# A change to a kernel

A Trainium2 kernel in raw Bass. Each change is traced through the code before it is run; then its result is given, and at the end why.

## The inputs

From the reference program:

~~~python
kernel_name = 'mk_prb_d1_jaxref_r8_05ca56'
~~~

The reference program's inputs, by name, type and shape:

~~~text
L0_attn_x: float32 [16, 256, 128]
L0_attn_conv_w: float32 [128, 1, 4]
L0_attn_conv_b: float32 [128]
L0_attn_W_r: float32 [128, 128]
L0_attn_b_r: float32 [128]
L0_attn_W_i: float32 [128, 128]
L0_attn_b_i: float32 [128]
L0_attn_log_a: float32 [128]
L0_attn_W_out: float32 [128, 128]
L0_attn_gamma: float32 [128]
L0_ffn_Wr: float32 [128, 8]
L0_ffn_W1: float32 [8, 128, 512]
L0_ffn_W2: float32 [8, 512, 128]
~~~

## The kernel

This version passes the check below. Parts that the changes do not touch are left out, as marked.

~~~python
from contextlib import ExitStack
import concourse.bass as bass
from concourse import mybir
F32 = mybir.dt.float32
I32 = mybir.dt.int32
F16 = mybir.dt.float16
F32R = mybir.dt.float32r
ALU = mybir.AluOpType
ACT = mybir.ActivationFunctionType
AX_X = mybir.AxisListType.X
P = 128
B, L, D = 16, 256, 128
T = B * L
E, F = 8, 512
CAP = T // E
C = 4
TC = T // C
SC = TC // L
NH = 8
HT = T // NH
NT = T // P
KF = F // P
WW = F + KF * D
ST = CAP // P
NS = E * ST
TAPS = 4
# ... lines 27 to 30 left out
ROUTER = 0
WR_T, WI_T, WO_T = E, E + D, E + 2 * D
CONV_W = E + 3 * D
CONV_B, BIAS_R, BIAS_I, LOG_A = (CONV_W + TAPS + i for i in range(4))
NPAR = LOG_A + 1
def rglru_moe_kernel(nc, x, params, gamma, weights, xn_rows, y_rows, out):
    x_rows = x.rearrange("b l d -> (b l) d")
    out_rows = out.rearrange("b l d -> (b l) d")
    def tile_rows(dram, t0, nt):
        return dram[t0 * P:(t0 + nt) * P, :].rearrange("(t p) d -> p t d", p=P)
    def own_rows(dram, t0, nt):
        return dram[0:T, :].rearrange("(p t) d -> p t d", t=NT)[:, t0:t0 + nt, :]
    def tiles(buf, t0, nt):
        return buf[:, t0 * D:(t0 + nt) * D].rearrange("p (t d) -> p t d", d=D)
    with ExitStack() as ctx:
        def sb(name, shape, dt=F32):
            return ctx.enter_context(nc.sbuf_tensor(name, shape, dt))
        def psum(name):
# ... lines 49 to 54 stand in the diff
        w_split = sb("w_split", [P, 4, 2, F], F32R)
        x_tok = sb("x_tok", [P, NT * D])
        xn_tok = sb("xn_tok", [P, NT * D])
        xnT = sb("xnT", [P, T])
        xc = sb("xc", [P, T])
        dec = sb("dec", [P, T])
        inp = sb("inp", [P, T])
        sca = sb("sca", [P, T])
        h_sb = sb("h_sb", [P, KF * CAP])
        xg_hi = sb("xg_hi", [P, CAP], F32R)
        xg_lo = sb("xg_lo", [P, CAP], F32R)
        ident = sb("ident", [P, P])
        centre = sb("centre", [P, P])
        w_router = sb("w_router", [P, P])
# ... lines 69 to 75 stand in the diff
        first_rows = sb("first_rows", [P, 1], I32)
# ... lines 77 to 83 stand in the diff
        std = sb("std", [P, NT])
        rstd = sb("rstd", [P, NT])
        nmr = sb("nmr", [P, NT])
        half_b = sb("half_b", [P, 2])
        lna = sb("lna", [P, 8])
        top = sb("top", [P, NT])
# ... lines 90 to 98 stand in the diff
        lo16 = sb("lo16", [P, NT], F16)
        in_block = sb("in_block", [P, ST, NT], F16)
        hi_val = sb("hi_val", [P, E, ST, NT], F16)
        empty = sb("empty", [P, E, ST])
        dump = sb("dump", [P, E, ST])
        idx_in = sb("idx_in", [P, NS], I32)
# ... lines 105 to 110 left out
        values = inp[:, T // 2:T].bitcast(F16).rearrange("p (v t) -> p v t", t=NT)
        low_eq = h_sb[:, :].bitcast(F16).rearrange("p (v t) -> p v t", t=NT)
        zeros = sca[:, 0:TC]
        gathered = xn_tok
# ... lines 115 to 117 left out
        bank = [psum(f"bank{i}") for i in range(8)]
        tp = [bank[0], bank[1]]
        conv_bank = [bank[2], bank[3]]
        xn_bank = [bank[4], bank[5], bank[0], bank[1]]
        centred = bank[7][:, 0:P]
        gate = [bank[4], bank[5]]
# ... lines 124 to 132 stand in the diff
        def w_hi(e):
            return w_split[:, e % 4, 0, :]
        def w_lo(e):
            return w_split[:, e % 4, 1, :]
        def tile_of(e, s):
            if e == E - 1 and s >= 1:
                return hbank[s - 1][:, 0:D]
# ... lines 140 to 146 stand in the diff
        par_in = sem("par_in")
        gam_in = sem("gam_in")
        w_in = [sem(f"w_in{e}") for e in range(E)]
        zeroed = sem("zeroed")
        zero_out = sem("zero_out")
        xn_out = sem("xn_out")
        eps_done = sem("eps_done")
# ... lines 154 to 160 stand in the diff
        diag_done = sem("diag_done")
        coef = sem("coef")
        lna_act = sem("lna_act")
        stat_done = sem("stat_done")
        std_done = sem("std_done")
        rstd_done = sem("rstd_done")
        nmr_done = sem("nmr_done")
        norm_act = sem("norm_act")
        norm_pool = sem("norm_pool")
        centre_done = sem("centre_done")
        centre_mm = sem("centre_mm")
# ... lines 172 to 175 left out
        xnT_done = sem("xnT_done")
        logits_done = sem("logits_done")
        route = sem("route")
        onehot_done = sem("onehot_done")
        run_done = sem("run_done")
        before_done = sem("before_done")
        shift_done = sem("shift_done")
# ... lines 183 to 187 left out
        dump_done = sem("dump_done")
# ... lines 189 to 216 left out
        y_mm = sem("y_mm")
        y_done = sem("y_done")
        scattered = sem("scattered")
        y_in = [sem(f"y_in{n}") for n in range(NH)]
        weighed = sem("weighed")
# ... lines 222 to 230 stand in the diff
                count = sum(t < 4 * (n + 1) for t in mine)
                if count:
                    eng.wait_ge(done, count)
        def transposed(eng, n):
            eng.wait_ge(xT_act, n + 1)
        def convolved(eng, n):
            if n < PE_CONV:
                eng.wait_ge(conv_act, n + 1)
# ... lines 239 to 246 stand in the diff
                    return b[:, 4 * (first - n0) * E:4 * (last - n0) * E].rearrange("p (t e) -> p t e", e=E)
        PE_AT = {0: "gates1", 1: "gates2", 2: "gates3", 4: "project0", 6: "project3",
                 7: "project4 project5 project6 project7"}
        PE_AFTER = {4: "project1", 5: "project2"}
        ACT_AT = {0: "decay0 gates1", 1: "gates2", 2: "gates3", 7: "squares5 squares6 squares7"}
# ... lines 252 to 259 left out
            for word in plan.get(e, "").split():
                stage = word.rstrip("0123456789")
                names[stage](int(word[len(stage):]))
        @block.sync
        def _(sp):
# ... lines 265 to 285 stand in the diff
            for n in range(0, NH, 2):
                sp.wait_ge(final_done, n + 1)
                sp.dma_start(tile_rows(out_rows, 4 * n, 4), tiles(ybuf, 4 * n, 4)).then_inc(stored, 16)
            sp.wait_ge(stored, 16 * NH)
        @block.gpsimd
        def _(pool):
# ... lines 292 to 296 left out
            g.memset(ident[:, :], 0.0).then_inc(fill, 1)
            g.memset(ones[:, :], 1.0).then_inc(fill, 1)
            g.memset(later[:, :], 0.0).then_inc(fill, 1)
            pool.wait_ge(fill, 1)
            g.affine_select(out=ident[:, :], in_=ident[:, :], compare_op=ALU.not_equal, fill=1.0, base=0,
                            pattern=[[-1, P]], channel_multiplier=1).then_inc(ident_done, 1)
            pool.wait_ge(fill, 3)
            g.affine_select(out=later[:, :], in_=later[:, :], compare_op=ALU.is_ge, fill=-1.0, base=0,
                            pattern=[[1, P]], channel_multiplier=-1).then_inc(consts, 1)
            g.iota(tok_id[:, :], [[1, NT]], base=-T // 2, channel_multiplier=NT, **exact).then_inc(consts, 1)
            g.iota(block_id[:, :, :], [[P, ST], [0, NT]], base=0, channel_multiplier=0, **exact).then_inc(consts, 1)
            g.iota(slot_in[:, :], [[P, ST]], base=0, channel_multiplier=1, **exact).then_inc(consts, 1)
            g.iota(spare[:, :, :], [[CAP, E], [P, ST]], base=T // 2, channel_multiplier=1,
                   **exact).then_inc(consts, 1)
            g.iota(first_rows[:, :], [[0, 1]], base=0, channel_multiplier=1).then_inc(rows_known, 1)
            def normalise(u):
                t0, nt = UNITS[u]
                pool.wait_ge(nmr_done, u + 1)
                for t in range(t0, t0 + nt):
                    if t in POOL_TILES:
                        g.tensor_scalar(xn_tok[:, t * D:(t + 1) * D], x_tok[:, t * D:(t + 1) * D], rstd[:, t:t + 1],
                                        nmr[:, t:t + 1], ALU.mult, ALU.add).then_inc(norm_pool, 1)
            def number(part):
                v0, v1 = part * P // 4, (part + 1) * P // 4
                g.iota(values[:, v0:v1, :], [[1, P // 4], [0, NT]], base=v0, channel_multiplier=0,
                       **exact).then_inc(valued, 1)
            for part in range(4):
                number(part)
            normalise(0)
            normalise(1)
            normalise(2)
            normalise(3)
            normalise(4)
            pool.wait_ge(par_in, 16)
            pool.wait_ge(ident_done, 1)
            for k in range(TAPS):
                g.tensor_scalar(diag[:, k, :], ident[:, :], par[:, CONV_W + k:CONV_W + k + 1], 0.0, ALU.mult,
                                ALU.add).then_inc(diag_done, 1)
            def gather(e):
                for s in range(e * ST, (e + 1) * ST):
                    g.indirect_dma_start(gathered[:, s * D:(s + 1) * D], None, xn_rows,
                                         bass.IndirectOffsetOnAxis(ap=idx_in[:, s:s + 1], axis=0)
                                         ).then_inc(gather_in[e], 16)
            def scatter(e):
                for s in range(e * ST, (e + 1) * ST):
                    pool.wait_ge(y_done, s + 1 if e == E - 1 else ST * (e + 1))
                    g.indirect_dma_start(y_rows, bass.IndirectOffsetOnAxis(ap=idx_out[:, s:s + 1], axis=0),
# ... lines 344 to 357 stand in the diff
                scatter(e)
                if e + AHEAD < E:
                    gather(e + AHEAD)
        @block.tensor
# ... lines 362 to 369 stand in the diff
                transposed(pe, n)
                group = [n0 <= n < n1 for n0, n1 in MARKED].index(True)
                for t in range(4 * n, 4 * n + 4):
                    o = (t - 4 * MARKED[group][0]) * E
                    last = mm(LOGITS[group][:, o:o + D], xT[:, t * P:(t + 1) * P], w_router[:, :],
                              start=True, stop=True)
                last.then_inc(logits_done, 1)
            for n in range(NH):
                if n >= 2:
                    transposed(pe, n - 2)
                for i in range(4):
                    t = 4 * n + i
# ... lines 382 to 394 stand in the diff
            def columns_of(n):
                normalised(pe, n)
                if n >= 4:
                    pe.wait_ge(xnT_done, n - 3)
                elif n >= 2:
                    transposed(pe, NH - 4 + n)
                for i in range(4):
                    t = 4 * n + i
# ... lines 403 to 413 stand in the diff
                        pe.wait_ge(idx_done, 2)
                cols = slice(n * HT, (n + 1) * HT)
                bnk = conv_bank[n % 2][:, :]
                src = xnT[:, cols].rearrange("d (s l) -> d s l", l=L)
                dst = bnk.rearrange("d (s l) -> d s l", l=L)
                for back in range(first, last_tap):
                    if back == 0:
                        ins = mm(bnk, diag[:, TAPS - 1, :], xnT[:, cols], start=True, stop=False)
                    else:
                        ins = mm(dst[:, :, back:], diag[:, TAPS - 1 - back, :], src[:, :, 0:L - back],
                                 start=False, stop=(back == TAPS - 1))
                if last_tap == TAPS:
                    ins.then_inc(conv_mm, 1)
            def gate_half(c, i):
# ... lines 428 to 431 left out
                else:
                    pe.wait_ge(xnT_done, NH)
                w = WR_T if i < 2 else WI_T
                mm(gate[n % 2][:, :], par[:, w:w + D], xc[:, c * TC + (i % 2) * HT:c * TC + (i % 2 + 1) * HT],
                   start=True, stop=True).then_inc(gate_mm, 1)
# ... lines 437 to 455 stand in the diff
                    pe.wait_ge(low_done, LOW_STARTS.index(t) + 1)
# ... lines 457 to 463 stand in the diff
                if e == 0:
                    pe.wait_ge(conv_act, PE_CONV)
                else:
                    pe.wait_ge(xg_lo_done, e)
                for i in range(ST):
                    s = e * ST + i
                    last = nc.tensor.transpose(xg_bank[:, i * P:(i + 1) * P],
                                               gathered[:, s * D:(s + 1) * D], ident[:, :])
                last.then_inc(xg_tp, 1)
            def up(e):
                pe.wait_ge(xg_lo_done, e + 1)
                pe.wait_ge(w_lo_done, e + 1)
                for k in range(KF):
# ... lines 477 to 480 left out
                    w = slice(k * P, (k + 1) * P)
                    mm(b, w_hi(e)[:, w], xg_hi[:, :], start=True, stop=False)
                    mm(b, w_hi(e)[:, w], xg_lo[:, :], start=False, stop=False)
                    mm(b, w_lo(e)[:, w], xg_hi[:, :], start=False, stop=True).then_inc(h_mm, 1)
            def down(e):
# ... lines 486 to 489 left out
                for s in range(ST):
                    for k in range(KF):
                        if s == 0:
                            pe.wait_ge(h_done, KF * e + k + 1)
                        last = mm(tile_of(e, s), h_sb[:, k * CAP + s * P:k * CAP + (s + 1) * P],
                                  w_raw[:, e, F + k * D:F + (k + 1) * D], start=(k == 0), stop=(k == KF - 1))
                    if s == ST - 1 or e == E - 1:
                        last.then_inc(y_mm, 1)
            def project(n):
                pe.wait_ge(scan_done, NH if n == 4 else n + 1)
                if n in TAKEN:
                    pe.wait_ge(sum_done, TAKEN[n] + 1)
                elif n < 4:
                    pe.wait_ge(gate_free, 4 * C)
                else:
                    pe.wait_ge(dump_done, 1)
                for i in range(4):
                    t = 4 * n + i
                    last = mm(obank[n][:, i * D:(i + 1) * D], hs[:, t * P:(t + 1) * P],
                              par[:, WO_T:WO_T + D], start=True, stop=True)
                last.then_inc(o_mm, 1)
# ... lines 511 to 523 left out
                    up(e + 1)
                stages(PE_AFTER, e, names)
        @block.scalar
        def _(act):
            a = nc.scalar.activation
            act.dma_start(par[:, ROUTER:ROUTER + D], params[:, ROUTER:ROUTER + D]).then_inc(router_in, 16)
# ... lines 530 to 536 stand in the diff
                if u == 0:
                    act.wait_ge(eps_done, 3)
# ... lines 539 to 551 stand in the diff
            def keep_columns(n):
                act.wait_ge(xn_tp, n + 1)
                a(xnT[:, n * HT:(n + 1) * HT], xn_bank[n % 4][:, :], ACT.Copy).then_inc(xnT_done, 1)
            untile(0)
            root(0)
# ... lines 557 to 575 stand in the diff
                act.wait_ge(w_in[e], 16)
                if e >= 4:
                    act.wait_ge(h_mm, KF * (e - 3))
                a(w_hi(e), w_raw[:, e, 0:F], ACT.Copy).then_inc(w_hi_done, 1)
            nc.scalar.preload_act_table_set("natural_log_exp_and_others")
            act.wait_ge(coef, 1)
            a(lna[:, 1:2], lna[:, 0:1], ACT.Exp, scale=-1.0).then_inc(lna_act, 1)
# ... lines 583 to 585 left out
            a(shifted[:, :, :], shifted[:, :, :], ACT.Exp).then_inc(exp_done, 1)
            def biased(n):
                act.wait_ge(conv_mm, n + 1)
                a(xc[:, n * HT:(n + 1) * HT], conv_bank[n % 2][:, :], ACT.Identity,
                  bias=par[:, CONV_B:CONV_B + 1]).then_inc(conv_act, 1)
            def gate_half(c, i):
                n = 4 * c + i
                dst, bias = (dec, 0) if i < 2 else (inp, 1)
# ... lines 594 to 596 left out
                o = c * TC + (i % 2) * HT
                a(dst[:, o:o + HT], gate[n % 2][:, :], ACT.Tanh, bias=half_b[:, bias:bias + 1],
                  scale=0.5).then_inc(gate_free, 1)
# ... lines 600 to 602 left out
            def power(c):
                cols = slice(c * TC, (c + 1) * TC)
# ... lines 605 to 607 left out
                a(dec[:, cols], dec[:, cols], ACT.Exp, bias=lna[:, 5:6], scale=lna[:, 5:6]).then_inc(decay_done, 1)
            def square(c):
                cols = slice(c * TC, (c + 1) * TC)
                if c == 0:
                    act.wait_ge(zero_out, 16 * C)
# ... lines 613 to 625 left out
            def scale(c):
                act.wait_ge(clip_done, c + 1)
                for n in (2 * c, 2 * c + 1):
                    cols = slice(n * HT, (n + 1) * HT)
                    a(sca[:, cols], sca[:, cols], ACT.Sqrt, bias=quarter).then_inc(scale_done, 1)
            def squares(n):
# ... lines 632 to 639 left out
                a(rms[:, 4 * n:4 * n + 4], ssq[:, 4 * n:4 * n + 4], ACT.Sqrt, bias=eps[:, 1:2],
                  scale=1.0 / D).then_inc(rms_std, 1)
# ... lines 642 to 653 left out
            names = {"gates": gates, "decay": decay, "power": power, "square": square, "scale": scale,
# ... lines 655 to 663 left out
            def weigh(n):
                act.wait_ge(y_in[n], 16)
                for t in range(4 * n, 4 * n + 4):
                    a(ybuf[:, t * D:(t + 1) * D], ybuf[:, t * D:(t + 1) * D], ACT.Copy,
                      scale=prob[:, t:t + 1]).then_inc(weighed, 1)
            def store(n):
                act.wait_ge(final_done, n + 1)
                act.dma_start(tile_rows(out_rows, 4 * n, 4), tiles(ybuf, 4 * n, 4)).then_inc(stored, 16)
# ... lines 672 to 675 left out
            weigh(5)
            store(3)
            weigh(7)
            store(5)
            store(7)
# ... lines 681 to 695 stand in the diff
                for t in range(t0, t0 + nt, 2):
                    for m, (l0, _) in enumerate(LOADS):
                        if l0 == t:
                            dve.wait_ge(x_in[m], 16)
                    v.bn_stats(stats[:, t:t + 2, :].rearrange("p t c -> p (t c)"),
                               x_tok[:, t * D:(t + 2) * D].rearrange("p (j d) -> p d j", j=2)
                               ).then_inc(stat_done, 1)
            def inverse(u):
                t0, nt = UNITS[u]
                cols = slice(t0, t0 + nt)
                dve.wait_ge(std_done, u + 1)
                v.reciprocal(rstd[:, cols], std[:, cols]).then_inc(rstd_done, 1)
                dve.wait_ge(rstd_done, u + 1)
                v.scalar_tensor_tensor(nmr[:, cols], stats[:, cols, 1], -1.0, rstd[:, cols], ALU.mult,
                                       ALU.mult).then_inc(nmr_done, 1)
            moments(0)
            dve.wait_ge(centre_mm, 1)
# ... lines 713 to 722 stand in the diff
            def put(ins):
                results[0] += 1
                ins.then_inc(route, 1)
                return results[0]
            def need(n):
# ... lines 728 to 735 stand in the diff
                need(put(v.tensor_reduce(top[:, t], logits(n0, n1), AX_X, ALU.max)))
                need(put(v.tensor_tensor(eq[:, t, :], logits(n0, n1), per_token(top[:, t], 4 * (n1 - n0)),
                                         ALU.is_equal)))
                need(put(v.tensor_tensor_scan(nth[:, :, :].rearrange("p t e -> p (t e)")[:, te],
# ... lines 740 to 765 stand in the diff
            def over(ap, n):
                return ap.unsqueeze(1).to_broadcast([P, n, NT])
            need(put(v.tensor_tensor(in_block[:, :, :], block_id[:, :, :], over(hi16[:, :], ST), ALU.is_equal)))
            need(number)
            v.tensor_tensor(hi_val[:, :, :, :], numbered[:, :, :].unsqueeze(2).to_broadcast([P, E, ST, NT]),
                            in_block[:, :, :].unsqueeze(1).to_broadcast([P, E, ST, NT]), ALU.mult
                            ).then_inc(hi_done, 1)
            dve.wait_ge(valued, 4)
            need(low)
            for t0, t1 in zip(LOW_STARTS, LOW_STARTS[1:] + (NT,)):
                t = slice(t0, t1)
# ... lines 777 to 782 stand in the diff
            v.tensor_scalar(dump[:, :, :], dump[:, :, :], float(T // 2), None, ALU.add).then_inc(dump_done, 1)
            dve.wait_ge(dump_done, 1)
            dve.wait_ge(table_done, 1)
# ... lines 786 to 795 stand in the diff
            dve.wait_ge(lna_act, 1)
            v.tensor_scalar(lna[:, 2:3], lna[:, 1:2], 1.0, None, ALU.add).then_inc(coef, 1)
            dve.wait_ge(coef, 4)
            v.reciprocal(lna[:, 3:4], lna[:, 2:3]).then_inc(coef, 1)
            def weights_rest(e):
                dve.wait_ge(w_hi_done, e + 1)
                v.tensor_tensor(w_lo(e), w_raw[:, e, 0:F], w_hi(e).bitcast(F32), ALU.subtract).then_inc(w_lo_done, 1)
            weights_rest(0)
            kept = put(v.tensor_scalar(keep[:, :], hi16[:, :], float(CAP), None, ALU.is_lt))
            dve.wait_ge(exp_done, 1)
            need(put(v.tensor_reduce(top[:, :], shifted[:, :, :], AX_X, ALU.add)))
            need(put(v.reciprocal(prob[:, :], top[:, :])))
            need(kept)
            v.tensor_tensor(prob[:, :], prob[:, :], keep[:, :], ALU.mult).then_inc(prob_done, 1)
            dve.wait_ge(lna_act, 2)
            v.tensor_scalar(lna[:, 5:6], lna[:, 4:5], lna[:, 6:7], 4.0, ALU.add, ALU.mult).then_inc(coef, 1)
            taps = [0]
            def convolve(first, last):
                cols = slice(first * HT, last * HT)
                src = xnT[:, cols].rearrange("d (s l) -> d s l", l=L)
                dst = xc[:, cols].rearrange("d (s l) -> d s l", l=L)
                for back in range(TAPS):
                    k = CONV_W + TAPS - 1 - back
                    if back == 0:
                        ins = v.tensor_scalar(xc[:, cols], xnT[:, cols], par[:, k:k + 1],
                                              par[:, CONV_B:CONV_B + 1], ALU.mult, ALU.add)
                    else:
                        dve.wait_ge(conv_dve, taps[0])
                        ins = v.scalar_tensor_tensor(dst[:, :, back:], src[:, :, 0:L - back], par[:, k:k + 1],
                                                     dst[:, :, back:], ALU.mult, ALU.add)
                    ins.then_inc(conv_dve, 1)
                    taps[0] += 1
            def columns_rest(e):
                dve.wait_ge(xg_done, e + 1)
                v.tensor_tensor(xg_lo[:, :], xg_bank[:, :], xg_hi[:, :].bitcast(F32),
                                ALU.subtract).then_inc(xg_lo_done, 1)
            def clip(c):
                cols = slice(c * TC, (c + 1) * TC)
                dve.wait_ge(square_done, c + 1)
                v.tensor_scalar(sca[:, cols], sca[:, cols], 1.0, -0.25, ALU.min, ALU.mult).then_inc(clip_done, 1)
            def halves(c):
                return [slice(n * HT, (n + 1) * HT) for n in (2 * c, 2 * c + 1)]
            def gated(c):
# ... lines 839 to 841 left out
                for half in halves(c):
                    last = v.scalar_tensor_tensor(inp[:, half], inp[:, half], 1.0, xc[:, half], ALU.add, ALU.mult)
                last.then_inc(gated_done, 1)
            def recur(n):
                half = slice(n * HT, (n + 1) * HT)
# ... lines 847 to 850 left out
                v.tensor_tensor(driven[:, :], inp[:, half], sca[:, half], ALU.mult).then_inc(input_done, 1)
                dve.wait_ge(input_done, n + 1)
                for s in range(HT // L):
                    o = n * HT + s * L
                    last = v.tensor_tensor_scan(hs[:, o:o + L], dec[:, o:o + L], driven[:, s * L:(s + 1) * L], 0.0,
                                                ALU.mult, ALU.add)
                last.then_inc(scan_done, 1)
# ... lines 858 to 866 left out
            def rows(n):
# ... lines 868 to 872 left out
                for i in range(4):
                    t = 4 * n + i
                    o = obank[n][:, i * D:(i + 1) * D]
                    v.scalar_tensor_tensor(o, o, rms[:, t:t + 1], gam[:, :], ALU.mult, ALU.mult).then_inc(attn_done, 1)
                dve.wait_ge(attn_done, 4 * (n + 1))
                cols = slice(4 * n * D, 4 * (n + 1) * D)
                v.tensor_tensor(x_tok[:, cols], x_tok[:, cols], obank[n][:, :], ALU.add).then_inc(sum_done, 1)
# ... lines 880 to 882 left out
            dve.wait_ge(xnT_done, NH)
# ... lines 884 to 895 left out
            for n in range(NH):
                dve.wait_ge(y_in[n], 16)
                dve.wait_ge(sum_done, n + 1)
                if n % 2 == 0:
                    for t in range(4 * n, 4 * n + 4):
                        cols = slice(t * D, (t + 1) * D)
                        last = v.scalar_tensor_tensor(ybuf[:, cols], ybuf[:, cols], prob[:, t:t + 1], x_tok[:, cols],
                                                      ALU.mult, ALU.add)
                else:
                    cols = slice(n * HT, (n + 1) * HT)
                    dve.wait_ge(weighed, 4 * (n // 2 + 1))
                    last = v.tensor_tensor(ybuf[:, cols], ybuf[:, cols], x_tok[:, cols], ALU.add)
                last.then_inc(final_done, 1)
def kernel(**inputs):
# ... lines 910 to 913 left out
    params = _np.concatenate([
        a["ffn_Wr"], a["attn_W_r"].T, a["attn_W_i"].T, a["attn_W_out"].T,
        a["attn_conv_w"].reshape(D, TAPS), a["attn_conv_b"].reshape(D, 1), a["attn_b_r"].reshape(D, 1),
        a["attn_b_i"].reshape(D, 1), a["attn_log_a"].reshape(D, 1)], axis=1)
    arrays = {
        "in_x": a["attn_x"],
        "in_params": _np.ascontiguousarray(params),
        "in_gamma": a["attn_gamma"],
        "in_weights": _np.ascontiguousarray(_np.concatenate([
            a["ffn_W1"].transpose(1, 0, 2),
            a["ffn_W2"].reshape(E, KF, P, D).transpose(2, 0, 1, 3).reshape(P, E, KF * D)], axis=2).reshape(P, E * WW)),
# ... lines 925 to 928 left out
    xn_rows = nc.dram_tensor("xn_rows", (T, D), F32, kind="Internal").ap()
    y_rows = nc.dram_tensor("y_rows", (2 * T, D), F32, kind="Internal").ap()
    out = nc.dram_tensor("out_0", (B, L, D), F32, kind="ExternalOutput").ap()
    rglru_moe_kernel(nc, *args, xn_rows, y_rows, out)
    r = _run(nc, [arrays], core_ids=[0])
    return r.results[0]["out_0"]
~~~

## The check

Each version is built for the chip and then run in the instruction-level simulator with its race detector on. The run must end, and the outputs must be finite and agree with the reference within bounds. A version can fail by a data race, a semaphore race, a deadlock, NaN or inf, wrong values, a read of memory that it has not written, or a refusal by the build. The simulator fills memory that was never written with NaN and refuses most reads of bytes that still belong to an earlier tile. The race detector takes semaphore waits and drains, with what follows from them, as order. Queue order serves between TensorE's matmuls and transposes, except in the row-tile case below; on another engine it does not order a compute instruction's write after an earlier compute instruction's read, whatever the distance. It also counts as data races, when nothing orders them, two engines on one PSUM bank and 32-partition quadrant, reads included; two matmuls from different row tiles of one tiling mode into one bank and quadrant; and two Pool instructions in which different Q7 cores both read or both write the same 16 partitions, the cores being counted from each operand's start partition. A wait on an engine's compute instruction covers its earlier compute instructions. Most reads of SBUF or PSUM bytes last written under another tensor's name are refused, padding included.

## Change 1, to the kernel above

~~~diff
--- before.py
+++ after.py
@@ -49,6 +49,7 @@
             return ctx.enter_context(nc.psum_tensor(name, [P, 512], F32))
         def sem(name):
             return ctx.enter_context(nc.semaphore(name))
+        PARTS = (20, 8, 4)
         par = sb("par", [P, NPAR])
         gam = sb("gam", [P, D])
         w_raw = sb("w_raw", [P, E, WW])
@@ -69,7 +70,7 @@
         diag = sb("diag", [P, TAPS, P])
         ones = sb("ones", [P, P], F16)
         later = sb("later", [P, P], F16)
-        offset = sb("offset", [P, E * NT], F16)
+        offset = sb("offset", [P, E * (NT - PARTS[-1])], F16)
         tok_id = sb("tok_id", [P, NT], F16)
         block_id = sb("block_id", [P, ST, NT], F16)
         slot_in = sb("slot_in", [P, ST])
@@ -77,7 +78,7 @@
         unused = sb("unused", [P, D])
         spare = sb("spare", [P, E, ST])
         emask = sb("emask", [P, NT, E])
-        tmask = sb("tmask", [P, E, NT])
+        tmask = [sb(f"tmask{i}", [P, E, n]) for i, n in enumerate(PARTS)]
         eps = sb("eps", [P, 3])
         quarter = eps[:, 2:3]
         stats = sb("stats", [P, NT, 3])
@@ -90,9 +91,9 @@
         eq = sb("eq", [P, NT, E])
         nth = sb("nth", [P, NT, E])
         shifted = sb("shifted", [P, NT, E])
-        onehot = sb("onehot", [P, E, NT], F16)
+        onehot = [sb(f"onehot{i}", [P, E, n], F16) for i, n in enumerate(PARTS)]
         numbered = sb("numbered", [P, E, NT], F16)
-        run = sb("run", [P, E, NT], F16)
+        run = [sb(f"run{i}", [P, E, n], F16) for i, n in enumerate(PARTS)]
         picked = sb("picked", [P, E, NT])
         rank = sb("rank", [P, NT])
         hi16 = sb("hi16", [P, NT], F16)
@@ -124,9 +125,9 @@
         hbank = [bank[0], bank[1], bank[2]]
         xg_bank = bank[3]
         tb = bank[6]
-        before = bank[3][:, 0:E * NT]
+        before = [bank[3][:, 0:E * (NT - PARTS[-1])], bank[7][:, 256:256 + E * PARTS[-1]]]
         table = bank[3][:, E * NT:E * NT + NS]
-        totals = bank[7][:, 256:256 + E]
+        totals = bank[2][:, 256:256 + E]
         obank = [bank[i] for i in (4, 5, 4, 5, 7, 4, 5, 7)]
         TAKEN = {2: 0, 3: 1, 5: 2, 6: 3, 7: 4}
         driven = bank[7]
@@ -140,7 +141,7 @@
             return tb[:, s * D:(s + 1) * D]
         UNITS = ((0, 4), (4, 4), (8, 8), (16, 8), (24, 8))
         NU = len(UNITS)
-        LOADS = ((0, 2), (2, 2), (4, 4), (8, 8), (16, 4), (20, 4), (24, 8))
+        LOADS = ((0, 2), (2, 2), (4, 4), (8, 4), (12, 4), (16, 4), (20, 4), (24, 4), (28, 4))
         NL = len(LOADS)
         x_in = [sem(f"x_in{m}") for m in range(NL)]
         router_in = sem("router_in")
@@ -154,7 +155,7 @@
         ident_done = sem("ident_done")
         fill = sem("fill")
         consts = sem("consts")
-        rehearsed = sem("rehearsed")
+        first_done = sem("first_done")
         rows_known = sem("rows_known")
         masks = sem("masks")
         valued = sem("valued")
@@ -222,9 +223,9 @@
         final_done = sem("final_done")
         stored = sem("stored")
         block = ctx.enter_context(nc.Block())
-        POOL_TILES = (2, 3, 6, 7, 9, 10, 11, 14, 15, 17, 18, 19, 22, 23, 25, 26, 27, 30, 31)
-        ACT_TILES = (0, 1, 4, 5, 8, 12, 13, 16, 20, 21, 24, 28, 29)
-        ACT_LOADS = (3, 6)
+        POOL_TILES = (2, 3, 6, 7, 9, 10, 11, 13, 14, 15, 17, 18, 19, 21, 22, 23, 25, 26, 27, 29, 30, 31)
+        ACT_TILES = (0, 1, 4, 5, 8, 12, 16, 20, 24, 28)
+        ACT_LOADS = (2,)
         PE_CONV = 2
         def normalised(eng, n):
             for done, mine in ((norm_act, ACT_TILES), (norm_pool, POOL_TILES)):
@@ -239,8 +240,8 @@
             else:
                 eng.wait_ge(conv_dve, TAPS * (n // 2))
         LOW_STARTS = (0, 10, 20, 28)
-        MARKED = ((0, 5), (5, 8))
-        LOGITS = (bank[6], bank[7])
+        MARKED = ((0, 5), (5, 7), (7, 8))
+        LOGITS = (bank[6], bank[7], bank[2])
         def logits(first, last):
             for b, (n0, n1) in zip(LOGITS, MARKED):
                 if n0 <= first and last <= n1:
@@ -265,21 +266,34 @@
             for m, (t0, nt) in enumerate(LOADS):
                 if m not in ACT_LOADS:
                     sp.dma_start(tiles(x_tok, t0, nt), tile_rows(x_rows, t0, nt)).then_inc(x_in[m], 16)
+            sp.dma_start(par[:, ROUTER + D:NPAR], params[:, ROUTER + D:NPAR]).then_inc(par_in, 16)
+            def load_weights(e):
+                sp.dma_start(w_raw[:, e, :], weights[:, e * WW:(e + 1) * WW]).then_inc(w_in[e], 16)
+            def store_tokens(u):
+                t0, nt = UNITS[u]
+                normalised(sp, (t0 + nt) // 4 - 1)
+                sp.dma_start(own_rows(xn_rows, t0, nt), tiles(xn_tok, t0, nt)).then_inc(xn_out, 16)
+            def clear(c):
+                sp.dma_start(y_rows[c * TC:(c + 1) * TC, :].rearrange("(p j) d -> p (j d)", p=P),
+                             zeros).then_inc(zero_out, 16)
             for m in range(NL):
                 sp.wait_ge(x_in[m], 16)
-            for e in range(2):
-                sp.dma_start(w_raw[:, e, :], weights[:, e * WW:(e + 1) * WW]).then_inc(w_in[e], 16)
+            sp.wait_ge(zeroed, 1)
+            clear(0)
+            clear(1)
+            load_weights(0)
+            store_tokens(0)
+            store_tokens(1)
+            store_tokens(2)
+            load_weights(1)
+            store_tokens(3)
+            store_tokens(4)
+            clear(2)
+            clear(3)
             sp.dma_start(gam[:, :], gamma.partition_broadcast(P)).then_inc(gam_in, 16)
-            for u, (t0, nt) in enumerate(UNITS):
-                normalised(sp, (t0 + nt) // 4 - 1)
-                sp.dma_start(own_rows(xn_rows, t0, nt), tiles(xn_tok, t0, nt)).then_inc(xn_out, 16)
-            sp.wait_ge(zeroed, 1)
-            for c in range(C):
-                sp.dma_start(y_rows[c * TC:(c + 1) * TC, :].rearrange("(p j) d -> p (j d)", p=P),
-                             zeros).then_inc(zero_out, 16)
             for e in range(2, E):
                 sp.wait_ge(gather_in[e - 2], 16 * ST)
-                sp.dma_start(w_raw[:, e, :], weights[:, e * WW:(e + 1) * WW]).then_inc(w_in[e], 16)
+                load_weights(e)
             sp.wait_ge(scattered, 16 * NS)
             for n in range(NH):
                 sp.dma_start(tiles(ybuf, 4 * n, 4), own_rows(y_rows, 4 * n, 4)).then_inc(y_in[n], 16)
@@ -344,14 +358,14 @@
                                          gathered[:, s * D:(s + 1) * D], None).then_inc(scattered, 16)
             pool.wait_ge(rows_known, 1)
             g.indirect_dma_start(unused[:, :], None, x_rows,
-                                 bass.IndirectOffsetOnAxis(ap=first_rows[:, 0:1], axis=0)).then_inc(rehearsed, 16)
-            pool.wait_ge(rehearsed, 16)
+                                 bass.IndirectOffsetOnAxis(ap=first_rows[:, 0:1], axis=0)).then_inc(first_done, 16)
             pool.wait_ge(xn_out, 16 * NU)
             pool.wait_ge(xn_tp, NH)
             pool.wait_ge(idx_done, 1)
             AHEAD = 4
             for e in range(AHEAD):
                 gather(e)
+            pool.wait_ge(first_done, 16)
             pool.wait_ge(idx_done, 2)
             pool.wait_ge(zero_out, 16 * C)
             for e in range(E):
@@ -362,8 +376,11 @@
         def _(pe):
             mm = nc.tensor.matmul
             pe.wait_ge(ident_done, 1)
-            for _ in range(7):
+            for _ in range(3):
                 mm(bank[7][:, 0:P], ident[:, :], ident[:, :], start=True, stop=True)
+            pe.wait_ge(fill, 2)
+            pe.wait_ge(masks, 1)
+            mm(before[0], ones[:, :], offset[:, :], start=True, stop=False)
             def router(n):
                 if n == 0:
                     pe.wait_ge(router_w, 1)
@@ -382,13 +399,14 @@
                     for m, (t0, nt) in enumerate(LOADS):
                         if t0 == t:
                             pe.wait_ge(x_in[m], 16)
+                    if t == 2:
+                        pe.wait_ge(router_in, 16)
+                        pe.wait_ge(centre_done, 1)
+                        mm(centred, centre[:, :], par[:, ROUTER:ROUTER + D], start=True,
+                           stop=True).then_inc(centre_mm, 1)
                     last = nc.tensor.transpose(tp[n % 2][:, i * P:(i + 1) * P],
                                                x_tok[:, t * D:(t + 1) * D], ident[:, :])
                 last.then_inc(tp_done, 1)
-                if n == 0:
-                    pe.wait_ge(router_in, 16)
-                    pe.wait_ge(centre_done, 1)
-                    mm(centred, centre[:, :], par[:, ROUTER:ROUTER + D], start=True, stop=True).then_inc(centre_mm, 1)
                 if n >= 1:
                     router(n - 1)
             router(NH - 1)
@@ -403,11 +421,10 @@
                     last = nc.tensor.transpose(xn_bank[n % 4][:, i * P:(i + 1) * P],
                                                xn_tok[:, t * D:(t + 1) * D], ident[:, :])
                 last.then_inc(xn_tp, 1)
-            for n in range(4):
-                columns_of(n)
             def conv(n, first, last_tap):
                 if n == 0 and first == 0:
                     pe.wait_ge(diag_done, TAPS)
+                    pe.wait_ge(dump_done, 1)
                 if first == 0:
                     pe.wait_ge(xnT_done, n + 1)
                     if n == 1:
@@ -437,19 +454,30 @@
             def gates(c):
                 for i in range(4):
                     gate_half(c, i)
-            pe.wait_ge(par_in, 16)
-            pe.wait_ge(masks, 3)
+            first, final = (b.rearrange("p (e t) -> p e t", e=E) for b in before)
+            def total(i, n):
+                return run[i][:, :, PARTS[i] - 1:PARTS[i]].to_broadcast([P, E, n])
+            pe.wait_ge(run_done, 2)
+            pe.wait_ge(onehot_done, 2)
             pe.wait_ge(consts, 5)
-            mm(before, ones[:, :], offset[:, :], start=True, stop=False)
-            pe.wait_ge(onehot_done, len(MARKED))
-            mm(before, later[:, :], onehot[:, :, :].rearrange("p e t -> p (e t)"), start=False, stop=False)
-            pe.wait_ge(run_done, 1)
-            mm(before, ones[:, :], run[:, :, :].rearrange("p e t -> p (e t)"), start=False,
-               stop=True).then_inc(before_done, 1)
-            mm(totals, ones[:, :], run[:, :, NT - 1], start=True, stop=True).then_inc(before_done, 1)
-            for n in range(4, NH):
+            mm(first[:, :, 0:PARTS[0]], ones[:, :], run[0][:, :, :], start=False, stop=False)
+            mm(first[:, :, 0:PARTS[0]], later[:, :], onehot[0][:, :, :], start=False, stop=False)
+            mm(first[:, :, PARTS[0]:], ones[:, :], total(0, PARTS[1]), start=False, stop=False)
+            mm(first[:, :, PARTS[0]:], later[:, :], onehot[1][:, :, :], start=False, stop=False)
+            mm(first[:, :, PARTS[0]:], ones[:, :], run[1][:, :, :], start=False, stop=True).then_inc(before_done, 1)
+            mm(before[1], ones[:, :], offset[:, 0:E * PARTS[2]], start=True, stop=False)
+            mm(final, ones[:, :], total(0, PARTS[2]), start=False, stop=False)
+            mm(final, ones[:, :], total(1, PARTS[2]), start=False, stop=False)
+            pe.wait_ge(onehot_done, 3)
+            mm(final, later[:, :], onehot[2][:, :, :], start=False, stop=False)
+            pe.wait_ge(run_done, 3)
+            mm(final, ones[:, :], run[2][:, :, :], start=False, stop=True).then_inc(before_done, 1)
+            pe.wait_ge(shift_done, 1)
+            for i, n in enumerate(PARTS):
+                last = mm(totals, ones[:, :], run[i][:, :, n - 1], start=(i == 0), stop=(i == len(PARTS) - 1))
+            last.then_inc(before_done, 1)
+            for n in range(7):
                 columns_of(n)
-            conv(0, 0, 2)
             pe.wait_ge(hi_done, 1)
             for t in range(NT):
                 if t in LOW_STARTS:
@@ -457,7 +485,8 @@
                 last = mm(table, low_eq[:, :, t], hi_val[:, :, :, t].rearrange("p e s -> p (e s)"),
                           start=(t == 0), stop=(t == NT - 1))
             last.then_inc(table_done, 1)
-            conv(0, 2, TAPS)
+            columns_of(7)
+            conv(0, 0, TAPS)
             conv(1, 0, TAPS)
             def turn(e):
                 pe.wait_ge(gather_in[e], 16 * ST)
@@ -530,7 +559,6 @@
             for m in ACT_LOADS:
                 t0, nt = LOADS[m]
                 act.dma_start(tiles(x_tok, t0, nt), tile_rows(x_rows, t0, nt)).then_inc(x_in[m], 16)
-            act.dma_start(par[:, ROUTER + D:NPAR], params[:, ROUTER + D:NPAR]).then_inc(par_in, 16)
             nc.scalar.preload_act_table_set("sqrt_and_others")
             def root(u):
                 t0, nt = UNITS[u]
@@ -539,13 +567,11 @@
                 act.wait_ge(stat_done, (t0 + nt) // 2)
                 a(std[:, t0:t0 + nt], stats[:, t0:t0 + nt, 2], ACT.Sqrt, bias=eps[:, 0:1],
                   scale=1.0 / D).then_inc(std_done, 1)
-            def normalise(u):
-                t0, nt = UNITS[u]
-                act.wait_ge(nmr_done, u + 1)
-                for t in range(t0, t0 + nt):
-                    if t in ACT_TILES:
-                        a(xn_tok[:, t * D:(t + 1) * D], x_tok[:, t * D:(t + 1) * D], ACT.Identity,
-                          scale=rstd[:, t:t + 1], bias=nmr[:, t:t + 1]).then_inc(norm_act, 1)
+            def normalise(t):
+                assert t in ACT_TILES
+                act.wait_ge(nmr_done, [t0 <= t < t0 + nt for t0, nt in UNITS].index(True) + 1)
+                a(xn_tok[:, t * D:(t + 1) * D], x_tok[:, t * D:(t + 1) * D], ACT.Identity,
+                  scale=rstd[:, t:t + 1], bias=nmr[:, t:t + 1]).then_inc(norm_act, 1)
             def untile(n):
                 act.wait_ge(tp_done, n + 1)
                 a(xT[:, n * HT:(n + 1) * HT], tp[n % 2][:, :], ACT.Copy).then_inc(xT_act, 1)
@@ -557,19 +583,24 @@
             untile(1)
             root(1)
             normalise(0)
+            normalise(1)
             untile(2)
             root(2)
-            normalise(1)
+            normalise(4)
             untile(3)
+            root(3)
+            normalise(5)
             untile(4)
-            normalise(2)
-            root(3)
+            normalise(8)
             untile(5)
             root(4)
+            normalise(12)
             untile(6)
+            normalise(16)
             untile(7)
-            normalise(3)
-            normalise(4)
+            normalise(20)
+            normalise(24)
+            normalise(28)
             for n in range(NH):
                 keep_columns(n)
             def lead(e):
@@ -681,15 +712,17 @@
         @block.vector
         def _(dve):
             v = nc.vector
+            v.memset(offset[:, :], -(P / 2 + 0.5) / P).then_inc(masks, 1)
             v.memset(emask[:, :, :], 1.0).then_inc(masks, 1)
-            v.memset(tmask[:, :, :], 1.0).then_inc(masks, 1)
-            v.memset(offset[:, :], -(P / 2 + 0.5) / P).then_inc(masks, 1)
-            v.memset(zeros, 0.0).then_inc(zeroed, 1)
-            dve.wait_ge(masks, 2)
-            v.memset(emask[:, :, 0:1], 0.0).then_inc(masks, 1)
-            v.memset(tmask[:, :, 0:1], 0.0).then_inc(masks, 1)
+            for mask in tmask:
+                v.memset(mask[:, :, :], 1.0).then_inc(masks, 1)
             dve.wait_ge(ident_done, 1)
             v.tensor_scalar(centre[:, :], ident[:, :], -1.0 / D, None, ALU.add).then_inc(centre_done, 1)
+            dve.wait_ge(masks, 2 + len(PARTS))
+            v.memset(emask[:, :, 0:1], 0.0).then_inc(masks, 1)
+            for mask in tmask:
+                v.memset(mask[:, :, 0:1], 0.0).then_inc(masks, 1)
+            v.memset(zeros, 0.0).then_inc(zeroed, 1)
             log_a = par[:, LOG_A:LOG_A + 1]
             def moments(u):
                 t0, nt = UNITS[u]
@@ -713,10 +746,10 @@
             v.tensor_copy(w_router[:, :], centred).then_inc(router_w, 1)
             moments(1)
             inverse(0)
+            moments(2)
             inverse(1)
-            moments(2)
+            moments(3)
             inverse(2)
-            moments(3)
             moments(4)
             inverse(3)
             results = [0]
@@ -728,8 +761,19 @@
                 dve.wait_ge(route, n)
             def per_token(ap, n):
                 return ap.unsqueeze(2).to_broadcast([P, n, E])
-            dve.wait_ge(masks, 5)
-            for n0, n1 in MARKED:
+            dve.wait_ge(masks, 3 + 2 * len(PARTS))
+            dve.wait_ge(consts, 5)
+            def numbers(part):
+                n0, n1 = MARKED[part]
+                t = slice(4 * n0, 4 * n1)
+                return put(v.tensor_tensor(numbered[:, :, t], onehot[part][:, :, :],
+                                           tok_id[:, t].unsqueeze(1).to_broadcast([P, E, 4 * (n1 - n0)]), ALU.mult))
+            def shift(part):
+                n0, n1 = MARKED[part]
+                t = slice(4 * n0, 4 * n1)
+                v.tensor_tensor(shifted[:, t, :], logits(n0, n1), per_token(top[:, t], 4 * (n1 - n0)),
+                                ALU.subtract).then_inc(shift_done, 1)
+            for part, (n0, n1) in enumerate(MARKED):
                 t = slice(4 * n0, 4 * n1)
                 te = slice(4 * n0 * E, 4 * n1 * E)
                 dve.wait_ge(logits_done, n1)
@@ -740,26 +784,31 @@
                                               emask[:, :, :].rearrange("p t e -> p (t e)")[:, te],
                                               eq[:, :, :].rearrange("p t e -> p (t e)")[:, te], 0.0, ALU.mult,
                                               ALU.add)))
-                v.scalar_tensor_tensor(onehot[:, :, t], nth[:, t, :].rearrange("p t e -> p e t"), 1.0,
+                v.scalar_tensor_tensor(onehot[part][:, :, :], nth[:, t, :].rearrange("p t e -> p e t"), 1.0,
                                        eq[:, t, :].rearrange("p t e -> p e t"), ALU.is_equal,
                                        ALU.mult).then_inc(onehot_done, 1)
-                if n0 == 0:
+                if part == 0:
                     inverse(4)
+                dve.wait_ge(onehot_done, part + 1)
+                v.tensor_tensor_scan(run[part][:, :, :].rearrange("p e t -> p (e t)"),
+                                     tmask[part][:, :, :].rearrange("p e t -> p (e t)"),
+                                     onehot[part][:, :, :].rearrange("p e t -> p (e t)"), 0.0, ALU.mult,
+                                     ALU.add).then_inc(run_done, 1)
+                if part < 2:
+                    numbers(part)
+                if part == 0:
                     dve.wait_ge(par_in, 16)
                     v.tensor_scalar(lna[:, 0:1], log_a, LOGA_FLOOR, None, ALU.max).then_inc(coef, 1)
                     v.tensor_scalar(lna[:, 6:7], log_a, -LOGA_FLOOR, 0.0, ALU.add, ALU.min).then_inc(coef, 1)
                     v.tensor_scalar(half_b[:, :], par[:, BIAS_R:BIAS_I + 1], 0.5, None, ALU.mult).then_inc(coef, 1)
-            dve.wait_ge(onehot_done, len(MARKED))
-            v.tensor_tensor_scan(run[:, :, :].rearrange("p e t -> p (e t)"),
-                                 tmask[:, :, :].rearrange("p e t -> p (e t)"),
-                                 onehot[:, :, :].rearrange("p e t -> p (e t)"), 0.0, ALU.mult,
-                                 ALU.add).then_inc(run_done, 1)
-            dve.wait_ge(consts, 5)
-            number = put(v.tensor_tensor(numbered[:, :, :], onehot[:, :, :],
-                                         tok_id[:, :].unsqueeze(1).to_broadcast([P, E, NT]), ALU.mult))
+            shift(2)
+            number = numbers(2)
+            first, final = (b.rearrange("p (e t) -> p e t", e=E) for b in before)
+            dve.wait_ge(before_done, 1)
+            put(v.tensor_tensor(picked[:, :, 0:20], first[:, :, 0:20], onehot[0][:, :, :], ALU.mult))
+            put(v.tensor_tensor(picked[:, :, 20:28], first[:, :, 20:28], onehot[1][:, :, :], ALU.mult))
             dve.wait_ge(before_done, 2)
-            need(put(v.tensor_tensor(picked[:, :, :].rearrange("p e t -> p (e t)"), before,
-                                     onehot[:, :, :].rearrange("p e t -> p (e t)"), ALU.mult)))
+            need(put(v.tensor_tensor(picked[:, :, 28:32], final, onehot[2][:, :, :], ALU.mult)))
             need(put(v.tensor_reduce(rank[:, :], picked[:, :, :].rearrange("p e t -> p t e"), AX_X, ALU.add)))
             need(put(v.tensor_scalar(hi16[:, :], rank[:, :], ROUND, -ROUND, ALU.add, ALU.add)))
             low = put(v.scalar_tensor_tensor(lo16[:, :], rank[:, :], P / 2 - 0.5, hi16[:, :], ALU.add, ALU.subtract))
@@ -777,6 +826,7 @@
                 v.tensor_tensor(low_eq[:, :, t], values[:, :, t],
                                 lo16[:, t].unsqueeze(1).to_broadcast([P, P, t1 - t0]),
                                 ALU.is_equal).then_inc(low_done, 1)
+            dve.wait_ge(before_done, 3)
             need(put(v.tensor_tensor(empty[:, :, :], slot_in[:, :].unsqueeze(1).to_broadcast([P, E, ST]),
                                      totals.unsqueeze(2).to_broadcast([P, E, ST]), ALU.is_ge)))
             need(put(v.tensor_tensor(dump[:, :, :], empty[:, :, :], spare[:, :, :], ALU.mult)))
@@ -786,10 +836,8 @@
             v.tensor_scalar(idx_in[:, :], table, float(T // 2), None, ALU.add).then_inc(idx_done, 1)
             v.tensor_tensor(idx_out[:, :], table, dump[:, :, :].rearrange("p e s -> p (e s)"),
                             ALU.add).then_inc(idx_done, 1)
-            for n0, n1 in MARKED:
-                t = slice(4 * n0, 4 * n1)
-                v.tensor_tensor(shifted[:, t, :], logits(n0, n1), per_token(top[:, t], 4 * (n1 - n0)),
-                                ALU.subtract).then_inc(shift_done, 1)
+            shift(0)
+            shift(1)
             dve.wait_ge(shift_done, len(MARKED))
             v.tensor_tensor(shifted[:, :, :], shifted[:, :, :], per_token(rstd[:, :], NT),
                             ALU.mult).then_inc(scaled_done, 1)
~~~

### Trace

1. Hunks in order.
   - PARTS (20, 8, 4) is added. offset shrinks to 224 columns. tmask, onehot and run become three tensors each.
   - before becomes bank 3 columns 0:224 plus bank 7 columns 256:288. totals moves to bank 2 columns 256:264.
   - LOADS grows to nine. rehearsed becomes first_done. The ACT and POOL tile sets shift, ACT_LOADS becomes (2,), MARKED has three groups, and LOGITS gains bank 2.
   - sync takes over the par load and reorders clears, weights and token stores.
   - gpsimd waits for its trial gather later.
   - tensor gets 3 warm-ups, an early offset matmul, centre at t == 2, a split rank computation, columns_of moved, and conv(0) whole and later.
   - scalar normalises tile by tile. vector has reordered masks, moments and a per-part routing chain.

2. Names and space. Per partition, offset loses 64 bytes. The three run and onehot pieces sum to the old 512 bytes each, and tmask to the old 1024. Nothing grows.

3. masks counts. offset is increment 1, emask 2, three tmask 5. `dve.wait_ge(masks, 2 + len(PARTS))` waits for 5, then four column clears make 9. `3 + 2 * len(PARTS)` is 9. PE waits `masks, 1`, which is offset, and `fill, 2`, which is ones after ident on the same engine. Both operands of the early matmul are written.

4. Tile sets. ACT has 10 tiles and POOL 22, disjoint, covering 0..31. `normalised` counts completions in list order. Act calls normalise on 0, 1, 4, 5, 8, 12, 16, 20, 24, 28, the list's order. For n = 0 the counts are 2 and 2, for n = 3 they are 6 and 10, and for n = 7 they are 10 and 22. All agree.

5. Can Act, DVE and PE wait in a ring at the start?
   - normalise(0) needs nmr_done 1, from inverse(0) after moments(1). It needs root(0), which Act issued earlier.
   - root(2) waits for stat_done 8, from moments(2), which follows inverse(0). normalise(4) needs inverse(1), which needs root(1).
   - root(3) waits for 12, from moments(3) after inverse(1). normalise(8) needs inverse(2), which needs root(2).
   - root(4) waits for 16, from moments(4) after inverse(2). normalise(16) needs inverse(3), which needs root(3), earlier on Act.
   - normalise(24) needs inverse(4), after part 0's one-hot. That needs logits_done 5, hence untile(4), and root(4) after untile(5). Act has issued both before normalise(24).
   No ring.

6. LOADS. Starts 0, 2, 4, 8, 12, 16, 20, 24, 28 are all even, so the step-2 loop of moments meets each start, and PE's per-tile loop does too. Act issues load 2 and SP the rest.

7. The centre matmul at t == 2 waits for router_in and centre_done. DVE writes centre before moments(0), needing only ident_done. It writes bank 7 columns 0:128; DVE copies it, and router(0) waits for router_w before logits begin. Router reaches bank 7 only at n = 5.

8. `pe.wait_ge(par_in, 16)` is removed. PE reads par weights in gate_half and project. conv(0, 0, TAPS) runs earlier on PE and has `pe.wait_ge(diag_done, TAPS)`. Pool writes diag after its own `pool.wait_ge(par_in, 16)`. So the load is ordered before PE's reads. Act's bias read follows conv_mm, so it is covered too. DVE keeps its own wait.

9. Rank arithmetic. later[p, j] is -1 where p > j. The inclusive count run summed over partitions, minus later partitions, minus 64.5 gives the shifted rank. Part 1 needs part 0's totals: `total(0, PARTS[1])` supplies column 19 of run[0]. Part 2 adds total(0) and total(1). Every column receives offset once: 224 in bank 3, 32 in bank 7. offset is 129/256, exact in fp16, and counts are small integers.

10. Accumulation bits. The offset matmul with start=True sets bits on bank 3 columns 0:224. Does another start=True touch bank 3 before the group ends? Logits use 6, 7, 2; transposes use 0, 1; centre uses 7. The table matmul starts after hi_done, by when both picked reads of bank 3 are done. In bank 7 the second group's start clears bits only. The Trainium skill's PSUM page says a first matmul clears the bits over the bank, not the data, so the logits in columns 0:64 survive for shift(1). In totals, the first of three matmuls starts and the others add.

11. Columns 0:20 of `first` end with stop=False although a later matmul stops. The PSUM page reports no observable effect of the last flag on hardware, and before_done is on the last matmul, which covers earlier ones. Harmless on hardware.

12. Bank collisions, the riskiest place.
   - Bank 7: PE writes before[1] after `run_done, 2` and `onehot_done, 2`. DVE's reduce and compare on logits part 1 precede that one-hot. Its next read of bank 7 follows `before_done, 2`. shift(1) comes later still, with PE on other banks.
   - Bank 2: PE writes totals after `shift_done, 1`. The first shift issued is shift(2), DVE's last read of those logits. empty reads totals after `before_done, 3`. conv(0) then writes bank 2, closed by the added `pe.wait_ge(dump_done, 1)`, as dump depends on empty.
   - Bank 3: DVE reads before[0] after before_done 1 while PE is on 7, 2, then 4, 5, 0, 1. conv(1) waits for idx_done 2, after table was read.
   - Banks 0 and 1: columns_of(2) and (3) wait for xT_act 7 and 8.

13. Does PE deadlock with DVE over ranks? PE waits for shift_done 1; shift(2) is issued before DVE waits for before_done 1. hi_done needs before_done 2, already issued. columns_of(6) needs xnT_done 3 from Act, after normalise(28). Act's keep_columns(7) needs the table, which needs DVE's low_eq, which needs nothing later of Act's. conv(0) needs dump_done: before dump, DVE waits only for before_done 3. No cycle.

14. DVE same-engine hazards. picked is written in three disjoint slices and `need` of the third covers them all. numbered is likewise three slices; `need(number)` takes the last. The scan waits for `onehot_done, part + 1`. shifted is scaled after shift_done 3, whatever the order 2, 0, 1. top is overwritten only after exp_done, which follows that chain.

15. SP order. zeroed comes from DVE early. Four clears give zero_out 64, and Pool's scatter waits for 64. Five stores give xn_out 80. Token stores wait for `normalised`, independent of SP's later work. The gathers overwrite xn_tok only after xn_out 80 and xn_tp 8. The trial gather writes unused alone, and its wait still precedes the scatters.

16. Operands: the broadcast moving operand is fp16 SBUF with shape [128, 8, n] matching the output; each picked op has one PSUM input. Nothing is illegal by the Trainium skill's rules. The waits in left-out lines 428 to 431 and 486 to 489 cannot be seen, but down(0) comes after xg_lo_done, hence after shift(0).

17. Weighing: no fault was found. The riskiest access is totals in bank 2 beside the last logits and conv(0), closed by `pe.wait_ge(shift_done, 1)` and `pe.wait_ge(dump_done, 1)`. The forecast is a pass.

Verdict before the run: it passes the check (chance of passing: 86 in 100).

### Result

The version passed the check.

## Why change 1 passed

A near version failed with a data race:

~~~text
PsumBankConflict: PSUM bank conflict (core 0): PE WRITE(bank2) and the earlier DVE READ(bank2) both use PSUM bank 2, partitions 0-31, and nothing orders them: the earlier instruction is DVE instruction #73 and engine PE is only synchronized with DVE instructions through #72.
Prior Instruction I-1574 : DVE TensorTensor wait:S[before_done]>=3 out=[dt.float32@empty_set:[[32, 128], [1, 32]]] in=[dt.float32@slot_in_set:[[4, 128], [0, 8], [1, 4]], dt.float32@bank2_set+256:[[512, 128], [1, 8], [0, 4]]] op=AluOpType.is_ge  update:S[route]++1
[cut]
~~~

From that version to this one:

~~~diff
--- before.py
+++ after.py
@@ -425,4 +425,5 @@
                 if n == 0 and first == 0:
                     pe.wait_ge(diag_done, TAPS)
+                    pe.wait_ge(dump_done, 1)
                 if first == 0:
                     pe.wait_ge(xnT_done, n + 1)
~~~

The likeliest break is bank 2, which has three uses in turn before the experts use it through `hbank`. It holds the last group's logits (`LOGITS = (bank[6], bank[7], bank[2])`), then `totals = bank[2][:, 256:256 + E]`, then conv(0), since `conv_bank = [bank[2], bank[3]]`. In the old kernel totals lay in bank 7, so conv(0) did not meet it.

The totals matmuls are held by `pe.wait_ge(shift_done, 1)`. DVE issues `shift(2)` first, and that is its last read of those logits. DVE then reads totals in the `empty` instruction after `dve.wait_ge(before_done, 3)`. conv(0) must follow that read. `pe.wait_ge(dump_done, 1)` ensures it, because dump is built from `empty` through `need` waits before dump_done rises.

The near version lacked only that line. Its message names the `is_ge` TensorTensor reading `bank2_set+256`, DVE #73, with PE synchronized only through #72. #72 is likely the last low_eq, which PE's low_done wait covers. The PE instruction is cut from the message, but in the printed code PE's next write to bank 2 after the totals is in conv(0), and the repair's wait stands at its head. `xnT_done` comes from Act and does not cover `empty`.

The deciding rule is in the check's text and on the PSUM page: two engines on one bank and quadrant must be ordered, even at disjoint columns. Here the columns overlap as well, since conv(0) writes all 512 columns of the bank. The PSUM page reports this as a hardware error on trn2; the near version on a chip: not run.

The trace in hindsight. The forecast was right. Step 12 decided it, by following bank 2 from shift(2) through `empty` to conv(0) and naming the dump_done wait. Step 17 ranked the same place first.

Step 9 is false in "offset is 129/256": the memset value is -(64 + 0.5)/128 = -129/256. Step 13 is false in "before dump, DVE waits only for before_done 3": it also meets `dve.wait_ge(valued, 4)` and the route waits, which Pool and DVE themselves feed, so no cycle arises.

Step 16 rested in part on left-out lines, 428 to 431 and 486 to 489. The pass settles that doubt for the simulator only.

To carry over. When a small PSUM result moves into a bank that a later matmul reuses, find the last read of that result by another engine and the wait that orders the matmul after that read; disjoint columns of the bank do not help.
